# A change to a kernel

A Trainium2 kernel in raw Bass. Each change is traced through the code before it is run; then its result is given, and at the end why.

## The inputs

From the reference program:

~~~python
kernel_name = 'mk_xattn_ffn_d1_seqx_r4_c6ec25'
~~~

The reference program's inputs, by name, type and shape:

~~~text
x: float32 [16, 128, 256]
ctx_1024: float32 [16, 128, 256]
L0_xattn_wqg: float32 [256]
L0_xattn_bqg: float32 [256]
L0_xattn_wkg: float32 [256]
L0_xattn_bkg: float32 [256]
L0_xattn_wvg: float32 [256]
L0_xattn_bvg: float32 [256]
L0_xattn_wql: float32 [256]
L0_xattn_bql: float32 [256]
L0_xattn_wkl: float32 [256]
L0_xattn_bkl: float32 [256]
L0_xattn_wvl: float32 [256]
L0_xattn_bvl: float32 [256]
L0_xattn_wp: float32 [256]
L0_xattn_bp: float32 [256]
L0_ffn_gate_w: float32 [256, 8]
L0_ffn_w1: float32 [8, 256, 1024]
L0_ffn_b1: float32 [8, 1024]
L0_ffn_w2: float32 [8, 1024, 256]
L0_ffn_b2: float32 [8, 256]
~~~

## The kernel

This version passes the check below. Parts that the changes do not touch are left out, as marked.

~~~python
from contextlib import ExitStack
import concourse.bass as bass
from concourse import mybir
ALU = mybir.AluOpType
ACT = mybir.ActivationFunctionType
AX = mybir.AxisListType
F32 = mybir.dt.float32
I32 = mybir.dt.int32
BF16 = mybir.dt.bfloat16
F16 = mybir.dt.float16
P = 128
EPS = 1e-5
BIG = 3.0e38
def after(eng, sem, value):
    if not isinstance(value, int) or value > 0:
        eng.wait_ge(sem, value)
def run_steps(eng, first, last, steady_from, steady_to, step):
    for i in range(first, steady_from):
        step(i, i)
    pairs = (steady_to - steady_from) // 2
    with eng.Fori(0, pairs) as pair:
        for u in range(2):
            step(pair * 2 + (steady_from + u), steady_from + u)
    for i in range(steady_from + 2 * pairs, last):
        step(i, i)
def xattn_moe_kernel(nc, x, ctx_in, wqg, bqg, wkg, bkg, wvg, bvg, wql, bql, wkl, bkl, wvl, bvl, wp, bp,
                     gate_w, w1, b1, w2, b2, out):
    T, _, D = x.shape
    E, _, F = w1.shape
    C = D // P
    FC = F // P
    NH = 4
    HD = D // NH
    TOKENS = T * P
    NB = 2 * TOKENS // P + E - 1
    ROWS = TOKENS + P
    SCALE = float(D) ** -0.5
    GROUPS = 4
    TG = T // GROUPS
    xn_dram = nc.dram_tensor("xn_rows", (ROWS, D + E), F32, kind="Internal").ap()
    acc_dram = nc.dram_tensor("acc_rows", (ROWS, D), F32, kind="Internal").ap()
    out_rows = out.rearrange("b s d -> (b s) d")
    with ExitStack() as ctx:
        def sb(name, shape, dt=F32):
            return ctx.enter_context(nc.sbuf_tensor(name, shape, dt))
        def sem(name):
            return ctx.enter_context(nc.semaphore(name))
        W1 = sb("W1", [P, E, C, F])
        W2 = sb("W2", [P, E, FC, D])
        X = sb("X", [P, T, D])
        XW = X[:, :, :].rearrange("p t d -> p (t d)")\
            .rearrange("p (n c f) -> p n c f", n=2, c=C)
        CX = sb("CX", [P, 2, NH, 2, HD])
        def carver(whole):
            used = [0]
            def piece(*shape):
                n = 1
                for s in shape:
                    n *= s
                a = whole[:, used[0]:used[0] + n]
                used[0] += n
                names = "abcd"[:len(shape)]
                return a.rearrange(f"p ({' '.join(names)}) -> p {' '.join(names)}", **dict(zip(names, shape)))
            return piece
        shared = sb("shared", [P, 30 * D])
        att = carver(shared)
        rout = carver(shared)
        exs = carver(shared)
        QW = att(2, D)
        QB = att(2, D)
        KW = att(2, D)
        KB = att(2, D)
        BP = att(D)
        ident = sb("ident", [P, P])
        ones = sb("ones", [P, P], BF16)
        notri = sb("notri", [P, P], BF16)
        vrows = sb("vrows", [NH * 2 + C, P])
        vcols = sb("vcols", [P, NH * 2 + C])
        b2rows = sb("b2rows", [E, D])
# ... lines 80 to 82 left out
        b1T = sb("b1T", [P, E * FC])
        GW = sb("GW", [P, C, E])
        half = sb("half", [P, 1])
# ... lines 86 to 95 left out
        rsum = sb("rsum", [P, 2, 4])
        rinv = sb("rinv", [P, 2, 4])
        rw = sb("rw", [P, 2, 4])
        aT = att(C, P)
        vT = att(2, NH, P)
        xn = sb("xn", [P, 2, D])
        xnT = sb("xnT", [P, C, P])
# ... lines 103 to 138 left out
        V = rout(2 * T * NB // 2)[:, :].bitcast(F16).rearrange("p (t b) -> p t b", b=NB)
# ... lines 140 to 143 left out
        gix = sb("gix", [P, 2], I32)
        six = sb("six", [P, 2], I32)
        XG = exs(2, D + E)
        XT = exs(2, C, P)
        hb = exs(FC, P)
        hT = exs(2, FC, P)
        Y = exs(2, D)
        B2 = sb("B2", [3, E, D], BF16)
        ones3 = sb("ones3", [3, P], BF16)
        ps = [ctx.enter_context(nc.psum_tensor(f"bank{n}", [P, 512], F32)) for n in range(8)]
# ... lines 154 to 159 left out
        pMisc = ps[6][:, T * E:3 * T * E]
        pTok = ps[7][:, 0:NB]
        pHT = [[ps[2 * n + m][:, :].rearrange("p (c n) -> p c n", n=P) for m in range(2)] for n in range(2)]
        pY = [ps[4][:, 0:D], ps[5][:, 0:D]]
        pGT = ps[6][:, 0:D].rearrange("p (c n) -> p c n", c=C)
        x_in = [sem(f"x_in{g}") for g in range(GROUPS)]
        c_in = [sem(f"c_in{n}") for n in range(2)]
        kc_in, qc_in, bp_in, v_in, w_in = sem("kc_in"), sem("qc_in"), sem("bp_in"), sem("v_in"), sem("w_in")
# ... lines 168 to 174 left out
        made = sem("made")
        zeroed = sem("zeroed")
        kscaled = sem("kscaled")
        vtr, vcopied = sem("vtr"), sem("vcopied")
        st1a, st1, rsa, rs_ok = sem("st1a"), sem("st1"), sem("rsa"), sem("rs_ok")
        qmul, q_ok, kmul, k_ok, xb_ok = sem("qmul"), sem("q_ok"), sem("kmul"), sem("k_ok"), sem("xb_ok")
        s_ok, max_ok, exp_ok, inv_ok, rw_ok, pr_ok = (sem("s_ok"), sem("max_ok"), sem("exp_ok"), sem("inv_ok"),
                                                      sem("rw_ok"), sem("pr_ok"))
# ... lines 183 to 191 left out
        comb_mul, comb_ok, comb_out, v_ok = sem("comb_mul"), sem("comb_ok"), sem("comb_out"), sem("v_ok")
        gix_ok, six_ok = sem("gix_ok"), sem("six_ok")
        xg_ok = [sem(f"xg_ok{n}") for n in range(2)]
        got_w = sem("got_w")
        gt_ok, gts_ok, h_ok, hb_ok, gelu_ok, y_ok, ys_ok, added = (
            sem("gt_ok"), sem("gts_ok"), sem("h_ok"), sem("hb_ok"), sem("gelu_ok"), sem("y_ok"), sem("ys_ok"),
            sem("added"))
        MADE = 14
        RS_FIRST = -3
        A_FIRST, A_LAST = -4, T + 4
        A_FROM, A_TO = 4, T - 4
        B_LAST = NB + 2
        B_FROM, B_TO = 3, NB - 2
        B_TO -= (B_TO - B_FROM) % 2
        assert (A_TO - A_FROM) % 2 == 0
        def tile_on(i):
            return not isinstance(i, int) or 0 <= i < T
        def block_on(i):
            return not isinstance(i, int) or 0 <= i < NB
        def group_loaded(eng, sems, t):
            if isinstance(t, int):
                eng.wait_ge(sems[t // TG], 16)
            else:
                for s in sems:
                    eng.wait_ge(s, 16)
        block = ctx.enter_context(nc.Block())
        @block.sync
        def _(sp):
            def load_group(dst, src, g, s):
                sp.dma_start(dst[:, g * TG:(g + 1) * TG, :],
                             src[g * TG:(g + 1) * TG].rearrange("t p d -> p t d")).then_inc(s, 16)
            def load_ctx(t, n):
                for r in range(2):
                    sp.dma_start(CX[:, n, :, r, :], ctx_in[bass.ds(t, 1)].rearrange("a p (h e) -> p (a h) e", e=HD))\
                      .then_inc(c_in[n], 16)
            load_group(X, x, 0, x_in[0])
            load_ctx(0, 0)
            for dst, srcs in ((KW, (wkg, wkl)), (KB, (bkg, bkl))):
                for n, src in enumerate(srcs):
                    sp.dma_start(dst[:, n, :], src.partition_broadcast(P)).then_inc(kc_in, 16)
            load_ctx(1, 1)
            load_group(X, x, 1, x_in[1])
            sp.dma_start(BP[:, :], bp.partition_broadcast(P)).then_inc(bp_in, 16)
            for g in range(2, GROUPS):
                load_group(X, x, g, x_in[g])
            sp.wait_ge(zeroed, 1)
            sp.dma_start(xn_dram[TOKENS:ROWS, :], pr.rearrange("p n a d -> p (n a d)")[:, 0:D + E]).then_inc(zero_out, 16)
            sp.dma_start(acc_dram[TOKENS:ROWS, :], pr[:, 0].rearrange("p a d -> p (a d)")).then_inc(zero_out, 16)
            def tiles(i, u):
                t = i + 4
                if tile_on(t) and not (isinstance(t, int) and t < 2):
                    sp.wait_ge(k_ok, t - 1)
                    sp.wait_ge(ct_ok, t - 1)
                    load_ctx(t, u % 2)
                t = i - 1
                if tile_on(t):
                    sp.wait_ge(x1_ok, t + 1)
                    sp.dma_start(acc_dram[bass.ds(t * P, P), :], X[:, bass.ds(t, 1), :].rearrange("p a d -> p (a d)"))\
                      .then_inc(x1_out, 16)
                t, n = i - 2, u % 2
                if tile_on(t):
                    sp.wait_ge(xn_ok, t + 1)
                    sp.dma_start(xn_dram[bass.ds(t * P, P), 0:D], xn[:, n, :]).then_inc(xn_out[n], 16)
                j = i
                if tile_on(j):
                    sp.dma_start(W1[:, :, :, :].rearrange("p e c f -> p (e c) f")[:, bass.ds(j, 1), :]
                                 .rearrange("p a f -> p (a f)"),
                                 w1.rearrange("e (c p) f -> (e c) p f", p=P)[bass.ds(j, 1)]
                                 .rearrange("a p f -> p (a f)")).then_inc(w_in, 16)
                    sp.dma_start(W2[:, :, :, :].rearrange("p e (h c) d -> p (e h) c d", h=2)[:, bass.ds(j, 1)]
                                 .rearrange("p a c d -> p (a c) d"),
                                 w2.rearrange("e (h c p) d -> (e h) p c d", h=2, p=P)[bass.ds(j, 1)]
                                 .rearrange("a p c d -> p (a c) d")).then_inc(w_in, 16)
            run_steps(sp, -2, T + 2, A_FROM, A_TO, tiles)
            sp.wait_ge(comb_ok, 1)
            sp.dma_start(xn_dram[0:TOKENS, D:D + E].rearrange("(t p) e -> p t e", p=P), comb).then_inc(comb_out, 16)
            sp.wait_ge(expert_ok, 1)
            sp.wait_ge(x1_out, 16 * T)
            sp.wait_ge(w_in, 16 * 2 * T)
            def stage(b, n):
                if block_on(b):
                    e = sp.value_load(expert[0:1, bass.ds(b, 1)], min_val=0, max_val=E - 1)
                    after(sp, h_ok, 2 * (b - 1))
                    if isinstance(b, int) and b == 1:
                        sp.wait_ge(xg_ok[0], 16)
                    sp.dma_start(XW[:, n], W1[:, bass.ds(e, 1)].rearrange("p a c f -> p (a c) f"))\
                      .then_inc(w1s_in[n], 16)
            run_steps(sp, 0, NB, B_FROM, B_TO, lambda i, u: stage(i, u % 2))
            TH = TG // 2
            sp.wait_ge(added, 16 * NB)
            for g in range(2 * GROUPS):
                rows = slice(g * TH * P, (g + 1) * TH * P)
                sp.dma_start(X[:, g * TH:(g + 1) * TH, :], acc_dram[rows, :].rearrange("(t p) d -> p t d", p=P))\
                  .then_inc(acc_in[g], 16)
            sp.wait_ge(res_out, 16 * 2 * GROUPS)
        @block.gpsimd
        def _(pool):
# ... lines 289 to 291 left out
            pool.memset(pr, 0.0).then_inc(zeroed, 1)
            pool.memset(half[:, :], -0.5).then_inc(made, 1)
            pool.memset(eps[:, :], EPS).then_inc(made, 1)
            pool.memset(ident[:, :], 0.0).then_inc(made, 1)
            pool.memset(ones[:, :], 1.0).then_inc(made, 1)
            pool.wait_ge(made, 4)
            pool.affine_select(out=ident[:, :], in_=ident[:, :], compare_op=ALU.not_equal, fill=1.0, base=0,
                               pattern=[[-1, P]], channel_multiplier=1).then_inc(made, 1)
            pool.memset(notri[:, :], 0.0).then_inc(zeroed, 1)
            pool.wait_ge(zeroed, 2)
            pool.affine_select(out=notri[:, :], in_=notri[:, :], compare_op=ALU.is_ge, fill=-1.0, base=-1,
                               pattern=[[1, P]], channel_multiplier=-1).then_inc(made, 1)
            pool.iota(iotaB128[:, :], pattern=[[P, NB]], base=0, channel_multiplier=0,
                      allow_small_or_imprecise_dtypes=True).then_inc(made, 1)
            pool.iota(iotaE[:, :], pattern=[[1, E]], base=-E, channel_multiplier=0,
                      allow_small_or_imprecise_dtypes=True).then_inc(made, 1)
            pool.iota(iotaB[:, :], pattern=[[1, NB]], base=0, channel_multiplier=0,
                      allow_small_or_imprecise_dtypes=True).then_inc(made, 1)
            pool.iota(iotaR[:, :], pattern=[[1, P]], base=0, channel_multiplier=0,
                      allow_small_or_imprecise_dtypes=True).then_inc(made, 1)
            pool.iota(tokid[:, :], pattern=[[P, T]], base=-TOKENS, channel_multiplier=1,
                      allow_small_or_imprecise_dtypes=True).then_inc(made, 1)
            pool.iota(slotno[:, :], pattern=[[0, 1]], base=0, channel_multiplier=1,
                      allow_small_or_imprecise_dtypes=True).then_inc(made, 1)
            pool.memset(onesE[:, :], 1.0).then_inc(made, 1)
            pool.memset(ones3[:, :], 1.0).then_inc(made, 1)
            pool.memset(segm[:, :, :], 1.0).then_inc(zeroed, 1)
            pool.wait_ge(zeroed, 3)
            pool.memset(segm[:, :, 0:1], 0.0).then_inc(zeroed, 1)
            def attention(i, u):
# ... lines 322 to 338 left out
                if tile_on(t):
# ... lines 340 to 343 left out
                    pool.tensor_tensor(k[:, n].rearrange("p g (h e) -> p g h e", e=HD), c,
                                       KW.rearrange("p g (h e) -> p g h e", e=HD), ALU.mult).then_inc(kmul, 1)
                    pool.wait_ge(kmul, t + 1)
                    pool.tensor_tensor(k[:, n], k[:, n], KB[:, :, :], ALU.add).then_inc(k_ok, 1)
                t = i
                if tile_on(t):
                    xt = X[:, bass.ds(t, 1), :].rearrange("p a d -> p (a d)")
                    pool.wait_ge(q_ok, t + 1)
                    pool.wait_ge(bp_in, 16)
                    pool.tensor_tensor(xt, xt, BP[:, :], ALU.add).then_inc(xb_ok, 1)
            run_steps(pool, A_FIRST, A_LAST, A_FROM, A_TO, attention)
            def by_expert(a):
                return a.rearrange("p (t o) -> p t o", o=1).broadcast_to([P, T, E])
            pool.wait_ge(w_ok, 2)
            pool.tensor_tensor(comb, mk[0], by_expert(wk2[:, 0, :]), ALU.mult).then_inc(comb_mul, 1)
            pool.tensor_tensor(combB, mk[1], by_expert(wk2[:, 1, :]), ALU.mult).then_inc(comb_mul, 1)
            pool.wait_ge(comb_mul, 2)
            pool.tensor_tensor(comb, comb, combB, ALU.add).then_inc(comb_ok, 1)
            for n in range(2):
                pool.wait_ge(ohb_ok, 1)
# ... lines 364 to 369 left out
            pool.wait_ge(xn_out[0], 16 * (T // 2))
            def experts(i, u):
                b, n = i + 2, u % 2
                if block_on(b):
                    after(pool, xg_ok[n], 8 * (b - n))
                    pool.tensor_copy(gix[:, n:n + 1], row_of[:, bass.ds(b, 1)]).then_inc(gix_ok, 1)
                    pool.wait_ge(xn_out[1], 16 * (T // 2))
                    pool.wait_ge(gix_ok, b + 1)
                    after(pool, gt_ok, b - 1)
                    after(pool, got_w, b - 1)
                    pool.sem_inc(waited_pool, 1)
                    pool.indirect_dma_start(out=XG[:, n, :], out_offset=None, in_=xn_dram,
                                            in_offset=bass.IndirectOffsetOnAxis(ap=gix[:, n:n + 1], axis=0))\
                        .then_inc(xg_ok[n], 16)
                b, n = i - 2, u % 2
                if block_on(b):
                    after(pool, added, 16 * b)
                    pool.tensor_copy(six[:, n:n + 1], row_of[:, bass.ds(b, 1)]).then_inc(six_ok, 1)
                    pool.wait_ge(x1_out, 16 * T)
                    pool.wait_ge(six_ok, b + 1)
                    pool.wait_ge(ys_ok, b + 1)
                    pool.sem_inc(waited_pool, 1)
                    pool.indirect_dma_start(out=acc_dram,
                                            out_offset=bass.IndirectOffsetOnAxis(ap=six[:, n:n + 1], axis=0),
                                            in_=Y[:, n, :], in_offset=None, compute_op=ALU.add,
                                            bounds_check=ROWS - 1, oob_is_err=True).then_inc(added, 16)
            run_steps(pool, -2, B_LAST, B_FROM, B_TO, experts)
        @block.scalar
        def _(act):
            for r, (wv, bv) in enumerate(((wvg, bvg), (wvl, bvl))):
                for m, src in enumerate((wv, bv)):
                    act.dma_start(vrows[m * NH:(m + 1) * NH, r * HD:(r + 1) * HD], src.rearrange("(h e) -> h e", e=HD))\
                       .then_inc(v_in, 16)
            act.dma_start(vrows[2 * NH:2 * NH + C, :], wp.rearrange("(c p) -> c p", p=P)).then_inc(v_in, 16)
            act.dma_start(b1rows[:, :], b1.rearrange("e (c p) -> (e c) p", p=P)).then_inc(v_in, 16)
            act.dma_start(GW[:, :, :], gate_w.rearrange("(c p) e -> p c e", p=P)).then_inc(v_in, 16)
            act.dma_start(b2rows[:, :], b2).then_inc(b2_in, 16)
            act.wait_ge(vtr, 2)
            act.activation(vcols[:, :], pMisc[:, 0:2 * NH + C], ACT.Copy).then_inc(vcopied, 1)
            act.activation(b1T[:, :], pMisc[:, 64:64 + E * FC], ACT.Copy).then_inc(vcopied, 1)
            act.wait_ge(vcopied, 2)
            act.activation(vcols[:, 2 * NH:], vcols[:, 2 * NH:], ACT.Copy, scale=2.0).then_inc(vcopied, 1)
            def attention(i, u):
                t = i - 1
                if tile_on(t):
                    act.wait_ge(at_ok, t + 1)
                    after(act, o_ok, t)
                    act.activation(aT, pAT, ACT.Copy).then_inc(as_ok, 1)
                t, n = i, u % 2
                if tile_on(t):
                    act.wait_ge(max_ok, t + 1)
                    after(act, pr_ok, t - 1)
                    for a in range(4):
                        act.activation(ex[:, n, a, :], pS[n][:, a // 2, a % 2, :], ACT.Exp, bias=nmax[:, n, a:a + 1],
                                       accum_out=rsum[:, n, a:a + 1]).then_inc(exp_ok, 1)
                t = i - 3
                if tile_on(t):
                    act.wait_ge(xt_ok, t + 1)
                    after(act, l_ok, t)
                    act.activation(xnT[:, :, :], pXT, ACT.Copy).then_inc(xts_ok, 1)
                t, n = i + 1, (u + 1) % 2
                if tile_on(t):
                    act.wait_ge(ct_ok, t + 1)
                    after(act, o_ok, t - 1)
                    for h in range(NH):
                        act.activation(vT[:, n, h, :], pCT[n][:, h, :], ACT.Identity,
                                       bias=vcols[:, NH + h:NH + h + 1], scale=vcols[:, h:h + 1]).then_inc(vt_ok, 1)
            run_steps(act, A_FIRST, A_LAST, A_FROM, A_TO, attention)
            act.wait_ge(b2_cut, 5)
            for r in range(3):
                act.dma_start(B2[r:r + 1, :, :], b2part[:, r, :]).then_inc(b2_placed, 16)
            act.wait_ge(gap_ok, 1)
            act.activation(ew, sel, ACT.Exp).then_inc(gate_exp, 1)
            def experts(i, u):
                b, n = i, u % 2
                if block_on(b):
                    after(act, y_ok, b - 1)
                    for m in range(2):
                        act.wait_ge(hb_ok, 2 * b + (m + 1))
                        act.activation(hT[:, n, 4 * m:4 * m + 4, :], hb[:, 4 * m:4 * m + 4, :], ACT.Gelu)\
                           .then_inc(gelu_ok, 1)
            run_steps(act, 0, B_LAST, B_FROM, B_TO, experts)
            TH = TG // 2
            for g in range(2 * GROUPS):
                rows = slice(g * TH * P, (g + 1) * TH * P)
                act.wait_ge(acc_in[g], 16)
                act.dma_start(out_rows[rows, :].rearrange("(t p) d -> p t d", p=P), X[:, g * TH:(g + 1) * TH, :])\
                   .then_inc(res_out, 16)
        @block.vector
        def _(dve):
            dve.wait_ge(kc_in, 16 * 4)
            dve.tensor_scalar(KW[:, :, :], KW[:, :, :], SCALE, None, ALU.mult).then_inc(kscaled, 1)
            dve.tensor_scalar(KB[:, :, :], KB[:, :, :], SCALE, None, ALU.mult).then_inc(kscaled, 1)
            def attention(i, u):
                t, n = i, u % 2
                if tile_on(t):
# ... lines 466 to 505 left out
                if tile_on(t):
# ... lines 507 to 515 left out
                    dve.tensor_tensor(pr[:, n], ex[:, n],
                                      rw[:, n, :].rearrange("p (a b) -> p a b", b=1).broadcast_to([P, 4, HD]),
                                      ALU.mult).then_inc(pr_ok, 1)
                t, n = i - 1, u % 2
                if tile_on(t):
                    xt = X[:, bass.ds(t, 1), :].rearrange("p a d -> p (a d)")
                    dve.wait_ge(xb_ok, t + 1)
                    dve.wait_ge(o_ok, t + 1)
                    dve.tensor_tensor(xt, pO, xt, ALU.add).then_inc(x1_ok, 1)
                    dve.wait_ge(x1_ok, t + 1)
                    after(dve, st2, t)
# ... lines 527 to 530 left out
                    after(dve, rsa, t + (1 - RS_FIRST))
                    dve.sem_inc(waited_dve, 1)
                    dve.bn_aggr(mv[:, n, 1, :], st6[:, 1, :]).then_inc(st2, 1)
            run_steps(dve, A_FIRST, A_LAST, A_FROM, A_TO, attention)
            dve.wait_ge(b2_in, 16)
            cuts = [0]
            def cut(ins):
                ins.then_inc(b2_cut, 1)
                cuts[0] += 1
                dve.wait_ge(b2_cut, cuts[0])
# ... lines 541 to 546 left out
            def chain(ins):
                ins.then_inc(route, 1)
                steps[0] += 1
                dve.wait_ge(route, steps[0])
            def over_e(a):
                return a.rearrange("p (t o) -> p t o", o=1).broadcast_to([P, T, E])
# ... lines 553 to 601 left out
            for h in range(N2 // 4):
                dve.tensor_tensor(ohR[:, 4 * h:4 * h + 4, :],
                                  iotaR[:, :].rearrange("p (o s) -> p o s", o=1).broadcast_to([P, 4, P]),
                                  slots[:, 4 * h:4 * h + 4].broadcast_to([P, 4, P]), ALU.is_equal).then_inc(ohr_ok, 1)
                if h == 1:
                    chain(dve.tensor_tensor(cmpb, iotaB128[:, :].rearrange("p (b o) -> p b o", o=1)
# ... lines 608 to 610 left out
                    chain(dve.tensor_reduce(ebf[:, :], cmpb, AX.X, ALU.add))
                    dve.tensor_scalar(expert[:, :], ebf[:, :], float(E - 1), None, ALU.min).then_inc(expert_ok, 1)
            dve.wait_ge(table_mm, N2)
            chain(dve.tensor_scalar(tv[:, :], pTok, 0.0, slotno[:, 0:1], ALU.is_ge, ALU.mult))
            dve.scalar_tensor_tensor(out=row_of[:, :], in0=pTok, scalar=float(TOKENS), in1=tv[:, :],
                                     op0=ALU.add, op1=ALU.add).then_inc(tok_ok, 1)
            dve.wait_ge(tok_ok, 1)
            dve.wait_ge(expert_ok, 1)
            def experts(i, u):
                b, n = i + 1, (u + 1) % 2
                if block_on(b):
                    dve.wait_ge(gt_ok, b + 1)
                    after(dve, h_ok, 2 * (b - 1))
                    dve.tensor_copy(XT[:, n], pGT).then_inc(gts_ok, 1)
                b, n = i, u % 2
                if block_on(b):
                    e = dve.value_load(expert[0:1, bass.ds(b, 1)], min_val=0, max_val=E - 1)
                    after(dve, ys_ok, b - 1)
                    dve.wait_ge(xg_ok[n], 8 * (b + 2 - n))
                    dve.tensor_copy(w_of[:, n:n + 1], XG[:, n, bass.ds(e + D, 1)]).then_inc(got_w, 1)
                    for m in range(2):
                        dve.wait_ge(h_ok, 2 * b + (m + 1))
                        after(dve, gelu_ok, 2 * b + (m - 1) if not isinstance(b, int) else 2 * b + m - 1)
                        dve.tensor_tensor(hb[:, 4 * m:4 * m + 4, :], pHT[n][m],
                                          b1T[:, bass.ds(e * FC + 4 * m, 4)].rearrange("p (c o) -> p c o", o=1)
                                          .broadcast_to([P, 4, P]), ALU.add).then_inc(hb_ok, 1)
                b, n = i - 1, (u - 1) % 2
                if block_on(b):
                    dve.wait_ge(y_ok, b + 1)
                    after(dve, added, 16 * (b - 1))
                    dve.wait_ge(got_w, b + 1)
                    dve.tensor_scalar(Y[:, n, :], pY[n], w_of[:, n:n + 1], None, ALU.mult).then_inc(ys_ok, 1)
            run_steps(dve, -1, B_LAST, B_FROM, B_TO, experts)
        @block.tensor
        def _(pe):
            pe.wait_ge(made, MADE)
            pe.wait_ge(v_in, 16 * 7)
            pe.transpose(pMisc[:, 0:2 * NH + C], vrows[:, :], ident[0:2 * NH + C, 0:2 * NH + C]).then_inc(vtr, 1)
            pe.transpose(pMisc[:, 64:64 + E * FC], b1rows[:, :], ident[0:E * FC, 0:E * FC]).then_inc(vtr, 1)
            def attention(i, u):
                t, n = i + 1, (u + 1) % 2
                if tile_on(t):
# ... lines 653 to 655 left out
                    for c in range(C):
                        for g in range(2):
                            for h in range(2):
                                ch = slice(c * P + h * HD, c * P + (h + 1) * HD)
                                mm = pe.matmul(pS[n][h * HD:(h + 1) * HD, c, g, :], q[:, n, g, ch], k[:, n, g, ch],
                                               start=True, stop=True)
                    mm.then_inc(s_ok, 1)
                t, n = i + 2, u % 2
                if tile_on(t):
# ... lines 665 to 678 left out
                if tile_on(t):
# ... lines 680 to 682 left out
                    for h in range(NH):
                        mm = pe.matmul(pO[:, h * HD:(h + 1) * HD], vT[:, n, h, :],
                                       aT[:, h // 2, (h % 2) * HD:(h % 2 + 1) * HD], start=True, stop=True)
                    mm.then_inc(o_ok, 1)
                t = i - 4
                if tile_on(t):
                    pe.wait_ge(xts_ok, t + 1)
                    for c in range(C):
                        mm = pe.matmul(pL[:, bass.ds(t, 1), :].rearrange("p a e -> p (a e)"), xnT[:, c, :], GW[:, c, :],
                                       start=(c == 0), stop=(c == C - 1))
                    mm.then_inc(l_ok, 1)
                t, n = i, u % 2
                if tile_on(t):
                    pe.wait_ge(pr_ok, t + 1)
                    after(pe, as_ok, t)
                    for c in range(C):
                        mm = pe.transpose(pAT[:, c, :], pr[:, n, 2 * c:2 * c + 2, :].rearrange("p g e -> p (g e)"),
                                          ident[:, :])
                    mm.then_inc(at_ok, 1)
            run_steps(pe, A_FIRST, A_LAST, A_FROM, A_TO, attention)
            pe.wait_ge(mask_ok, 1)
            pe.matmul(pMisc[:, 0:T * E], notri[:, :], chosen[:, :], start=True, stop=True)
            pe.matmul(pMisc[:, T * E:2 * T * E], ones[:, :], chosen[:, :], start=True, stop=True).then_inc(rank_ok, 1)
            for t in range(2 * T):
                pe.wait_ge(ohr_ok, t // 4 + 1)
                pe.wait_ge(v_ok, t // T + 1)
                pe.matmul(pTok, ohR[:, t, :], V[:, t, :], start=(t == 0), stop=(t == 2 * T - 1)).then_inc(table_mm, 1)
            pe.wait_ge(w_in, 16 * 2 * T)
            pe.wait_ge(b2_placed, 16 * 3)
            pe.wait_ge(expert_ok, 1)
            def experts(i, u):
                b, n = i + 1, (u + 1) % 2
                if block_on(b):
                    pe.wait_ge(xg_ok[n], 8 * (b + 2 - n))
                    after(pe, gts_ok, b)
                    for c in range(C):
                        mm = pe.transpose(pGT[:, c, :], XG[:, n, c * P:(c + 1) * P], ident[:, :])
                    mm.then_inc(gt_ok, 1)
                b, n = i, u % 2
                if block_on(b):
                    pe.wait_ge(w1s_in[n], 8 * (b + 2 - n))
                    pe.wait_ge(gts_ok, b + 1)
                    after(pe, hb_ok, 2 * (b - 1))
                    for m in range(2):
                        for f in range(4 * m, 4 * m + 4):
                            for c in range(C):
                                mm = pe.matmul(pHT[n][m][:, f % 4, :], XW[:, n, c, f * P:(f + 1) * P], XT[:, n, c, :],
                                               start=(c == 0), stop=(c == C - 1))
                        mm.then_inc(h_ok, 1)
                b, n = i - 1, (u - 1) % 2
                if block_on(b):
                    e = pe.value_load(expert[0:1, bass.ds(b, 1)], min_val=0, max_val=E - 1)
                    pe.wait_ge(gelu_ok, 2 * (b + 1))
                    after(pe, ys_ok, b - 1)
                    for f in range(FC):
                        pe.matmul(pY[n], hT[:, n, f, :], W2[:, bass.ds(e, 1), f, :].rearrange("p a d -> p (a d)"),
                                  start=(f == 0), stop=False)
                    pe.matmul(pY[n], ones3[:, :], B2[:, bass.ds(e, 1), :].rearrange("p a d -> p (a d)"),
                              start=False, stop=True).then_inc(y_ok, 1)
            run_steps(pe, -1, B_LAST, B_FROM, B_TO, experts)
_INS = ["x", "ctx_1024", "L0_xattn_wqg", "L0_xattn_bqg", "L0_xattn_wkg", "L0_xattn_bkg", "L0_xattn_wvg", "L0_xattn_bvg",
        "L0_xattn_wql", "L0_xattn_bql", "L0_xattn_wkl", "L0_xattn_bkl", "L0_xattn_wvl", "L0_xattn_bvl", "L0_xattn_wp",
        "L0_xattn_bp", "L0_ffn_gate_w", "L0_ffn_w1", "L0_ffn_b1", "L0_ffn_w2", "L0_ffn_b2"]
def kernel(**inputs):
# ... lines 747 to 752 left out
    for name in _INS:
        a = _np.ascontiguousarray(inputs[name])
        arrays[f"in_{name}"] = a
        args.append(nc.dram_tensor(f"in_{name}", a.shape, _mybir.dt.from_np(a.dtype), kind="ExternalInput").ap())
    args.append(nc.dram_tensor("out_0", inputs["x"].shape, _mybir.dt.float32, kind="ExternalOutput").ap())
# ... lines 758 to 761 left out
~~~

## The check

Each version is built for the chip and then run in the instruction-level simulator with its race detector on. The run must end, and the outputs must be finite and agree with the reference within bounds. A version can fail by a data race, a semaphore race, a deadlock, NaN or inf, wrong values, a read of memory that it has not written, or a refusal by the build. The simulator fills memory that was never written with NaN and refuses most reads of bytes that still belong to an earlier tile.

## Change 1, to the kernel above

~~~diff
--- before.py
+++ after.py
@@ -14,14 +14,16 @@
 def after(eng, sem, value):
     if not isinstance(value, int) or value > 0:
         eng.wait_ge(sem, value)
-def run_steps(eng, first, last, steady_from, steady_to, step):
-    for i in range(first, steady_from):
-        step(i, i)
-    pairs = (steady_to - steady_from) // 2
-    with eng.Fori(0, pairs) as pair:
-        for u in range(2):
-            step(pair * 2 + (steady_from + u), steady_from + u)
-    for i in range(steady_from + 2 * pairs, last):
+def run_steps(eng, first, last, steady, step):
+    i = first
+    for begin, end in steady:
+        for i in range(i, begin):
+            step(i, i)
+        with eng.Fori(0, (end - begin) // 2) as pair:
+            for u in (begin, begin + 1):
+                step(pair * 2 + u, u)
+        i = end
+    for i in range(i, last):
         step(i, i)
 def xattn_moe_kernel(nc, x, ctx_in, wqg, bqg, wkg, bkg, wvg, bvg, wql, bql, wkl, bkl, wvl, bvl, wp, bp,
                      gate_w, w1, b1, w2, b2, out):
@@ -35,6 +37,8 @@
     NB = 2 * TOKENS // P + E - 1
     ROWS = TOKENS + P
     SCALE = float(D) ** -0.5
+    XSCALE = 256.0
+    WSCALE = 2.0 ** 14
     GROUPS = 4
     TG = T // GROUPS
     xn_dram = nc.dram_tensor("xn_rows", (ROWS, D + E), F32, kind="Internal").ap()
@@ -45,11 +49,18 @@
             return ctx.enter_context(nc.sbuf_tensor(name, shape, dt))
         def sem(name):
             return ctx.enter_context(nc.semaphore(name))
-        W1 = sb("W1", [P, E, C, F])
+        W1 = sb("W1", [P, E, C, 2, F], F16)
         W2 = sb("W2", [P, E, FC, D])
+        W1in = W2[:, :, :, :].rearrange("p e c d -> p e (c d)")\
+            .rearrange("p e (c f) -> p e c f", f=F)
+        w1sq = sb("w1sq", [P, E, C])
+        w1sum = sb("w1sum", [P, E])
+        w1pow2 = sb("w1pow2", [P, E])
+        w1scale = sb("w1scale", [P, E])
+        h_unscale = sb("h_unscale", [P, E])
         X = sb("X", [P, T, D])
-        XW = X[:, :, :].rearrange("p t d -> p (t d)")\
-            .rearrange("p (n c f) -> p n c f", n=2, c=C)
+        XW = X[:, :, :].rearrange("p t d -> p (t d)").bitcast(F16)\
+            .rearrange("p (n c r f) -> p n c r f", n=2, c=C, r=2)
         CX = sb("CX", [P, 2, NH, 2, HD])
         def carver(whole):
             used = [0]
@@ -73,6 +84,7 @@
         BP = att(D)
         ident = sb("ident", [P, P])
         ones = sb("ones", [P, P], BF16)
+        ones32 = sb("ones32", [P, P])
         notri = sb("notri", [P, P], BF16)
         vrows = sb("vrows", [NH * 2 + C, P])
         vcols = sb("vcols", [P, NH * 2 + C])
@@ -96,6 +108,7 @@
         rsum = sb("rsum", [P, 2, 4])
         rinv = sb("rinv", [P, 2, 4])
         rw = sb("rw", [P, 2, 4])
+        squares = att(F // 2)[:, :].bitcast(BF16)
         aT = att(C, P)
         vT = att(2, NH, P)
         xn = sb("xn", [P, 2, D])
@@ -144,7 +157,7 @@
         gix = sb("gix", [P, 2], I32)
         six = sb("six", [P, 2], I32)
         XG = exs(2, D + E)
-        XT = exs(2, C, P)
+        XT = exs(2 * C * P)[:, :].bitcast(F16).rearrange("p (n r c t) -> p n r c t", n=2, r=2, c=C)
         hb = exs(FC, P)
         hT = exs(2, FC, P)
         Y = exs(2, D)
@@ -176,6 +189,10 @@
         zeroed = sem("zeroed")
         kscaled = sem("kscaled")
         vtr, vcopied = sem("vtr"), sem("vcopied")
+        w1_in = [sem(f"w1_in{e}") for e in range(E)]
+        sq_ok, sqsum_ok, wsum_ok, wpow_ok, scale_step, scale_ok = (
+            sem("sq_ok"), sem("sqsum_ok"), sem("wsum_ok"), sem("wpow_ok"), sem("scale_step"), sem("scale_ok"))
+        high_ok, low_ok = sem("high_ok"), sem("low_ok")
         st1a, st1, rsa, rs_ok = sem("st1a"), sem("st1"), sem("rsa"), sem("rs_ok")
         qmul, q_ok, kmul, k_ok, xb_ok = sem("qmul"), sem("q_ok"), sem("kmul"), sem("k_ok"), sem("xb_ok")
         s_ok, max_ok, exp_ok, inv_ok, rw_ok, pr_ok = (sem("s_ok"), sem("max_ok"), sem("exp_ok"), sem("inv_ok"),
@@ -192,20 +209,27 @@
         comb_mul, comb_ok, comb_out, v_ok = sem("comb_mul"), sem("comb_ok"), sem("comb_out"), sem("v_ok")
         gix_ok, six_ok = sem("gix_ok"), sem("six_ok")
         xg_ok = [sem(f"xg_ok{n}") for n in range(2)]
-        got_w = sem("got_w")
+        got_w, xh_ok = sem("got_w"), sem("xh_ok")
         gt_ok, gts_ok, h_ok, hb_ok, gelu_ok, y_ok, ys_ok, added = (
             sem("gt_ok"), sem("gts_ok"), sem("h_ok"), sem("hb_ok"), sem("gelu_ok"), sem("y_ok"), sem("ys_ok"),
             sem("added"))
-        MADE = 14
+        MADE = 15
         RS_FIRST = -3
         A_FIRST, A_LAST = -4, T + 4
-        A_FROM, A_TO = 4, T - 4
+        STEADY = ((4, E), (E, T - 4))
         B_LAST = NB + 2
         B_FROM, B_TO = 3, NB - 2
         B_TO -= (B_TO - B_FROM) % 2
-        assert (A_TO - A_FROM) % 2 == 0
+        B_STEADY = ((B_FROM, B_TO),)
         def tile_on(i):
             return not isinstance(i, int) or 0 <= i < T
+        def squares_on(u):
+            return 0 <= u < E
+        def cut_on(u):
+            return E <= u < 2 * E
+        def w1_loaded(eng, e):
+            for s in ([w1_in[e]] if isinstance(e, int) else w1_in):
+                eng.wait_ge(s, 16)
         def block_on(i):
             return not isinstance(i, int) or 0 <= i < NB
         def group_loaded(eng, sems, t):
@@ -252,31 +276,29 @@
                 if tile_on(t):
                     sp.wait_ge(xn_ok, t + 1)
                     sp.dma_start(xn_dram[bass.ds(t * P, P), 0:D], xn[:, n, :]).then_inc(xn_out[n], 16)
-                j = i
-                if tile_on(j):
-                    sp.dma_start(W1[:, :, :, :].rearrange("p e c f -> p (e c) f")[:, bass.ds(j, 1), :]
-                                 .rearrange("p a f -> p (a f)"),
-                                 w1.rearrange("e (c p) f -> (e c) p f", p=P)[bass.ds(j, 1)]
-                                 .rearrange("a p f -> p (a f)")).then_inc(w_in, 16)
-                    sp.dma_start(W2[:, :, :, :].rearrange("p e (h c) d -> p (e h) c d", h=2)[:, bass.ds(j, 1)]
-                                 .rearrange("p a c d -> p (a c) d"),
-                                 w2.rearrange("e (h c p) d -> (e h) p c d", h=2, p=P)[bass.ds(j, 1)]
-                                 .rearrange("a p c d -> p (a c) d")).then_inc(w_in, 16)
-            run_steps(sp, -2, T + 2, A_FROM, A_TO, tiles)
+                e = i + 4
+                if isinstance(e, int) and 0 <= e < E:
+                    sp.dma_start(W1in[:, e], w1[e].rearrange("(c p) f -> p c f", p=P)).then_inc(w1_in[e], 16)
+                e = i - 12
+                if isinstance(e, int) and 0 <= e < E:
+                    sp.wait_ge(low_ok, C * (e + 1))
+                    sp.dma_start(W2[:, e], w2[e].rearrange("(c p) d -> p c d", p=P)).then_inc(w_in, 16)
+            run_steps(sp, -4, E, STEADY[:1], tiles)
+            run_steps(sp, E, T + 4, STEADY[1:], tiles)
             sp.wait_ge(comb_ok, 1)
             sp.dma_start(xn_dram[0:TOKENS, D:D + E].rearrange("(t p) e -> p t e", p=P), comb).then_inc(comb_out, 16)
             sp.wait_ge(expert_ok, 1)
             sp.wait_ge(x1_out, 16 * T)
-            sp.wait_ge(w_in, 16 * 2 * T)
+            sp.wait_ge(low_ok, C * E)
             def stage(b, n):
                 if block_on(b):
                     e = sp.value_load(expert[0:1, bass.ds(b, 1)], min_val=0, max_val=E - 1)
                     after(sp, h_ok, 2 * (b - 1))
                     if isinstance(b, int) and b == 1:
                         sp.wait_ge(xg_ok[0], 16)
-                    sp.dma_start(XW[:, n], W1[:, bass.ds(e, 1)].rearrange("p a c f -> p (a c) f"))\
+                    sp.dma_start(XW[:, n], W1[:, bass.ds(e, 1)].rearrange("p a c r f -> p (a c) r f"))\
                       .then_inc(w1s_in[n], 16)
-            run_steps(sp, 0, NB, B_FROM, B_TO, lambda i, u: stage(i, u % 2))
+            run_steps(sp, 0, NB, B_STEADY, lambda i, u: stage(i, u % 2))
             TH = TG // 2
             sp.wait_ge(added, 16 * NB)
             for g in range(2 * GROUPS):
@@ -294,7 +316,8 @@
             pool.memset(eps[:, :], EPS).then_inc(made, 1)
             pool.memset(ident[:, :], 0.0).then_inc(made, 1)
             pool.memset(ones[:, :], 1.0).then_inc(made, 1)
-            pool.wait_ge(made, 4)
+            pool.memset(ones32[:, :], 1.0).then_inc(made, 1)
+            pool.wait_ge(made, 5)
             pool.affine_select(out=ident[:, :], in_=ident[:, :], compare_op=ALU.not_equal, fill=1.0, base=0,
                                pattern=[[-1, P]], channel_multiplier=1).then_inc(made, 1)
             pool.memset(notri[:, :], 0.0).then_inc(zeroed, 1)
@@ -351,7 +374,10 @@
                     pool.wait_ge(q_ok, t + 1)
                     pool.wait_ge(bp_in, 16)
                     pool.tensor_tensor(xt, xt, BP[:, :], ALU.add).then_inc(xb_ok, 1)
-            run_steps(pool, A_FIRST, A_LAST, A_FROM, A_TO, attention)
+            run_steps(pool, A_FIRST, E, STEADY[:1], attention)
+            pool.wait_ge(wsum_ok, 1)
+            pool.tensor_tensor(w1pow2[:, :], w1sum[:, :], half[:, :].broadcast_to([P, E]), ALU.pow).then_inc(wpow_ok, 1)
+            run_steps(pool, E, A_LAST, STEADY[1:], attention)
             def by_expert(a):
                 return a.rearrange("p (t o) -> p t o", o=1).broadcast_to([P, T, E])
             pool.wait_ge(w_ok, 2)
@@ -393,7 +419,7 @@
                                             out_offset=bass.IndirectOffsetOnAxis(ap=six[:, n:n + 1], axis=0),
                                             in_=Y[:, n, :], in_offset=None, compute_op=ALU.add,
                                             bounds_check=ROWS - 1, oob_is_err=True).then_inc(added, 16)
-            run_steps(pool, -2, B_LAST, B_FROM, B_TO, experts)
+            run_steps(pool, -2, B_LAST, B_STEADY, experts)
         @block.scalar
         def _(act):
             for r, (wv, bv) in enumerate(((wvg, bvg), (wvl, bvl))):
@@ -422,6 +448,19 @@
                     for a in range(4):
                         act.activation(ex[:, n, a, :], pS[n][:, a // 2, a % 2, :], ACT.Exp, bias=nmax[:, n, a:a + 1],
                                        accum_out=rsum[:, n, a:a + 1]).then_inc(exp_ok, 1)
+                if squares_on(u):
+                    w1_loaded(act, i)
+                    for c in range(C):
+                        after(act, sq_ok, C * i + c)
+                        act.activation(squares, W1in[:, bass.ds(i, 1), c, :].rearrange("p a f -> p (a f)"), ACT.Square,
+                                       accum_out=w1sq[:, bass.ds(i, 1), c]).then_inc(sq_ok, 1)
+                if cut_on(u):
+                    e = i - E
+                    act.wait_ge(scale_ok, 2)
+                    for c in range(C):
+                        act.activation(W1[:, bass.ds(e, 1), c, 0, :].rearrange("p a f -> p (a f)"),
+                                       W1in[:, bass.ds(e, 1), c, :].rearrange("p a f -> p (a f)"), ACT.Copy,
+                                       scale=w1scale[:, bass.ds(e, 1)]).then_inc(high_ok, 1)
                 t = i - 3
                 if tile_on(t):
                     act.wait_ge(xt_ok, t + 1)
@@ -434,13 +473,19 @@
                     for h in range(NH):
                         act.activation(vT[:, n, h, :], pCT[n][:, h, :], ACT.Identity,
                                        bias=vcols[:, NH + h:NH + h + 1], scale=vcols[:, h:h + 1]).then_inc(vt_ok, 1)
-            run_steps(act, A_FIRST, A_LAST, A_FROM, A_TO, attention)
+            run_steps(act, A_FIRST, E, STEADY[:1], attention)
+            run_steps(act, E, A_LAST, STEADY[1:], attention)
             act.wait_ge(b2_cut, 5)
             for r in range(3):
                 act.dma_start(B2[r:r + 1, :, :], b2part[:, r, :]).then_inc(b2_placed, 16)
             act.wait_ge(gap_ok, 1)
             act.activation(ew, sel, ACT.Exp).then_inc(gate_exp, 1)
             def experts(i, u):
+                b, n = i + 1, (u + 1) % 2
+                if block_on(b):
+                    act.wait_ge(gt_ok, b + 1)
+                    after(act, h_ok, 2 * (b - 1))
+                    act.activation(XT[:, n, 0], pGT, ACT.Copy, scale=XSCALE).then_inc(xh_ok, 1)
                 b, n = i, u % 2
                 if block_on(b):
                     after(act, y_ok, b - 1)
@@ -448,7 +493,7 @@
                         act.wait_ge(hb_ok, 2 * b + (m + 1))
                         act.activation(hT[:, n, 4 * m:4 * m + 4, :], hb[:, 4 * m:4 * m + 4, :], ACT.Gelu)\
                            .then_inc(gelu_ok, 1)
-            run_steps(act, 0, B_LAST, B_FROM, B_TO, experts)
+            run_steps(act, -1, B_LAST, B_STEADY, experts)
             TH = TG // 2
             for g in range(2 * GROUPS):
                 rows = slice(g * TH * P, (g + 1) * TH * P)
@@ -531,7 +576,27 @@
                     after(dve, rsa, t + (1 - RS_FIRST))
                     dve.sem_inc(waited_dve, 1)
                     dve.bn_aggr(mv[:, n, 1, :], st6[:, 1, :]).then_inc(st2, 1)
-            run_steps(dve, A_FIRST, A_LAST, A_FROM, A_TO, attention)
+                if cut_on(u):
+                    e = i - E
+                    for c in range(C):
+                        dve.wait_ge(high_ok, C * e + (c + 1))
+                        dve.scalar_tensor_tensor(out=W1[:, bass.ds(e, 1), c, 1, :].rearrange("p a f -> p (a f)"),
+                                                 in0=W1in[:, bass.ds(e, 1), c, :].rearrange("p a f -> p (a f)"),
+                                                 scalar=w1scale[:, bass.ds(e, 1)],
+                                                 in1=W1[:, bass.ds(e, 1), c, 0, :].rearrange("p a f -> p (a f)"),
+                                                 op0=ALU.mult, op1=ALU.subtract).then_inc(low_ok, 1)
+            run_steps(dve, A_FIRST, E, STEADY[:1], attention)
+            dve.wait_ge(sqsum_ok, 1)
+            dve.tensor_scalar(w1sum[:, :], pMisc[:, 0:E], 1e-30, None, ALU.max).then_inc(wsum_ok, 1)
+            dve.wait_ge(wpow_ok, 1)
+            power, undone = w1pow2[:, :].bitcast(I32), h_unscale[:, :].bitcast(I32)
+            dve.tensor_scalar(power, power, 0x7F800000, None, ALU.bitwise_and).then_inc(scale_step, 1)
+            dve.wait_ge(scale_step, 1)
+            dve.tensor_scalar(undone, power, -1.0, float(0x7F000000), ALU.mult, ALU.add).then_inc(scale_step, 1)
+            dve.tensor_scalar(w1scale[:, :], w1pow2[:, :], WSCALE, None, ALU.mult).then_inc(scale_ok, 1)
+            dve.wait_ge(scale_step, 2)
+            dve.tensor_scalar(h_unscale[:, :], h_unscale[:, :], 1.0 / (WSCALE * XSCALE), None, ALU.mult)               .then_inc(scale_ok, 1)
+            run_steps(dve, E, A_LAST, STEADY[1:], attention)
             dve.wait_ge(b2_in, 16)
             cuts = [0]
             def cut(ins):
@@ -619,9 +684,10 @@
             def experts(i, u):
                 b, n = i + 1, (u + 1) % 2
                 if block_on(b):
-                    dve.wait_ge(gt_ok, b + 1)
+                    dve.wait_ge(xh_ok, b + 1)
                     after(dve, h_ok, 2 * (b - 1))
-                    dve.tensor_copy(XT[:, n], pGT).then_inc(gts_ok, 1)
+                    dve.scalar_tensor_tensor(out=XT[:, n, 1], in0=pGT, scalar=XSCALE, in1=XT[:, n, 0],
+                                             op0=ALU.mult, op1=ALU.subtract).then_inc(gts_ok, 1)
                 b, n = i, u % 2
                 if block_on(b):
                     e = dve.value_load(expert[0:1, bass.ds(b, 1)], min_val=0, max_val=E - 1)
@@ -631,16 +697,18 @@
                     for m in range(2):
                         dve.wait_ge(h_ok, 2 * b + (m + 1))
                         after(dve, gelu_ok, 2 * b + (m - 1) if not isinstance(b, int) else 2 * b + m - 1)
-                        dve.tensor_tensor(hb[:, 4 * m:4 * m + 4, :], pHT[n][m],
-                                          b1T[:, bass.ds(e * FC + 4 * m, 4)].rearrange("p (c o) -> p c o", o=1)
-                                          .broadcast_to([P, 4, P]), ALU.add).then_inc(hb_ok, 1)
+                        dve.scalar_tensor_tensor(out=hb[:, 4 * m:4 * m + 4, :], in0=pHT[n][m],
+                                                 scalar=h_unscale[:, bass.ds(e, 1)],
+                                                 in1=b1T[:, bass.ds(e * FC + 4 * m, 4)]
+                                                 .rearrange("p (c o) -> p c o", o=1).broadcast_to([P, 4, P]),
+                                                 op0=ALU.mult, op1=ALU.add).then_inc(hb_ok, 1)
                 b, n = i - 1, (u - 1) % 2
                 if block_on(b):
                     dve.wait_ge(y_ok, b + 1)
                     after(dve, added, 16 * (b - 1))
                     dve.wait_ge(got_w, b + 1)
                     dve.tensor_scalar(Y[:, n, :], pY[n], w_of[:, n:n + 1], None, ALU.mult).then_inc(ys_ok, 1)
-            run_steps(dve, -1, B_LAST, B_FROM, B_TO, experts)
+            run_steps(dve, -1, B_LAST, B_STEADY, experts)
         @block.tensor
         def _(pe):
             pe.wait_ge(made, MADE)
@@ -699,7 +767,13 @@
                         mm = pe.transpose(pAT[:, c, :], pr[:, n, 2 * c:2 * c + 2, :].rearrange("p g e -> p (g e)"),
                                           ident[:, :])
                     mm.then_inc(at_ok, 1)
-            run_steps(pe, A_FIRST, A_LAST, A_FROM, A_TO, attention)
+            run_steps(pe, A_FIRST, E, STEADY[:1], attention)
+            pe.wait_ge(sq_ok, C * E)
+            for c in range(C):
+                mm = pe.matmul(pMisc[:, 0:E], ones32[:, :], w1sq[:, :, c], start=(c == 0), stop=(c == C - 1))
+            mm.then_inc(sqsum_ok, 1)
+            pe.wait_ge(wsum_ok, 1)
+            run_steps(pe, E, A_LAST, STEADY[1:], attention)
             pe.wait_ge(mask_ok, 1)
             pe.matmul(pMisc[:, 0:T * E], notri[:, :], chosen[:, :], start=True, stop=True)
             pe.matmul(pMisc[:, T * E:2 * T * E], ones[:, :], chosen[:, :], start=True, stop=True).then_inc(rank_ok, 1)
@@ -707,7 +781,7 @@
                 pe.wait_ge(ohr_ok, t // 4 + 1)
                 pe.wait_ge(v_ok, t // T + 1)
                 pe.matmul(pTok, ohR[:, t, :], V[:, t, :], start=(t == 0), stop=(t == 2 * T - 1)).then_inc(table_mm, 1)
-            pe.wait_ge(w_in, 16 * 2 * T)
+            pe.wait_ge(w_in, 16 * E)
             pe.wait_ge(b2_placed, 16 * 3)
             pe.wait_ge(expert_ok, 1)
             def experts(i, u):
@@ -726,8 +800,10 @@
                     for m in range(2):
                         for f in range(4 * m, 4 * m + 4):
                             for c in range(C):
-                                mm = pe.matmul(pHT[n][m][:, f % 4, :], XW[:, n, c, f * P:(f + 1) * P], XT[:, n, c, :],
-                                               start=(c == 0), stop=(c == C - 1))
+                                for w, x in ((0, 0), (0, 1), (1, 0)):
+                                    mm = pe.matmul(pHT[n][m][:, f % 4, :], XW[:, n, c, w, f * P:(f + 1) * P],
+                                                   XT[:, n, x, c, :], start=(c == 0 and w == 0 and x == 0),
+                                                   stop=(c == C - 1 and w == 1))
                         mm.then_inc(h_ok, 1)
                 b, n = i - 1, (u - 1) % 2
                 if block_on(b):
@@ -739,7 +815,7 @@
                                   start=(f == 0), stop=False)
                     pe.matmul(pY[n], ones3[:, :], B2[:, bass.ds(e, 1), :].rearrange("p a d -> p (a d)"),
                               start=False, stop=True).then_inc(y_ok, 1)
-            run_steps(pe, -1, B_LAST, B_FROM, B_TO, experts)
+            run_steps(pe, -1, B_LAST, B_STEADY, experts)
 _INS = ["x", "ctx_1024", "L0_xattn_wqg", "L0_xattn_bqg", "L0_xattn_wkg", "L0_xattn_bkg", "L0_xattn_wvg", "L0_xattn_bvg",
         "L0_xattn_wql", "L0_xattn_bql", "L0_xattn_wkl", "L0_xattn_bkl", "L0_xattn_wvl", "L0_xattn_bvl", "L0_xattn_wp",
         "L0_xattn_bp", "L0_ffn_gate_w", "L0_ffn_w1", "L0_ffn_b1", "L0_ffn_w2", "L0_ffn_b2"]
~~~

### Trace

1. Diff inventory.
- `run_steps` takes a tuple of steady ranges.
- W1 becomes F16 `[P, E, C, 2, F]`. `W1in` is an fp32 view over W2. New tiles are w1sq, w1sum, w1pow2, w1scale, h_unscale and ones32. `XW` and `XT` become F16 views.
- `squares` is carved from `att`. New semaphores are w1_in[e], sq_ok, sqsum_ok, wsum_ok, wpow_ok, scale_step, scale_ok, high_ok, low_ok and xh_ok. MADE becomes 15.
- sp: w1 goes to W1in early, and w2 goes to W2 late behind low_ok. pool: ones32 and a pow at the midpoint. act: squares, high cuts and XT high parts. dve: scales, low parts and the unscale. pe: a column sum into pMisc and three products per weight chunk.
- Attention is partly left out, and so are the PSUM layout lines 154 to 159. Nothing is guessed at there.

2. Sizes. The old loads walk `(e c)` and `(e h)` with h=2 over T steps, and hb slices give FC=8, so F=1024, C=2, D=256 and E=T/2. `e = i - 12` with last T+4 must cover E, which fits T=16, E=8, NB=39. W1 was 8·2·1024·4 = 65536 B and is now 8·2·2·1024·2 = 65536 B. W1in has 2·1024 words per expert, equal to W2's 8·256. XW has 8192 halves = 2·2·2·1024. XT has 1024 halves = 2·2·2·128. The other growth is under 1 KiB. `squares` adds 512 words to the 30·D carve; part of that carve is hidden, so its total cannot be formed.

3. Does `run_steps` visit each index once? For STEADY[:1]=((4,8),) and first=-4, it runs -4..3 as ints, two pairs give 4..7, then i=8 and range(8,8) is empty. For ((8,12),) from 8, range(8,8) is empty, the pairs give 8..11, then 12..19. The parity of u stays i's parity. B_STEADY is (3,37): 0..2 (or from -1 or -2), 17 pairs, then the tail. Every index runs exactly once.

4. sp loads. `e = i + 4` as an int at i=-4..3 loads experts 0..7. The new trips i=-4 and -3 would load ctx tiles 0 and 1, but `t < 2` skips them. In the loops i is dynamic, so both isinstance tests are false. For i=12..19, `e = i - 12` is 0..7 behind `low_ok >= C*(e+1)`, which is 2..16. The pe wait `16 * E` matches eight DMAs.

5. Can the W2 load overwrite a W1in still in use? The dve low part is the last reader of W1in[e], and low_ok 2(e+1) covers its two chunks. It waited `high_ok, C * e + (c + 1)`, so act's read is finished, and act's squares came before it. The W1in load is ordered with all of them through w1_in. Closed.

6. act squares. i=0..3 wait w1_in[i]; i=4..7 wait all eight. sp's last load is at i=3, which waits k_ok 6, ct_ok 6, x1_ok 3 and xn_ok 2. Visible act work needed for x1 of tile 2 includes Exp of tile 2 (act i=2), aT of tile 2 (act i=3) and vT of tile 2 (act i=1), all before act's i=4 squares. The writers of xn are hidden. The output `squares` is reused, and `after(act, sq_ok, C * i + c)` waits out each preceding write: 0 skipped, then 1, up to 15. Accumulator outputs are separate fp32 columns.

7. Do the midpoint waits form a cycle? pe after its i=7 waits sq_ok 16. act reaches the second square of i=7 after at_ok 7 (pe i=6) and max_ok 8 (needs s_ok 8, pe i=6). dve must finish i=7: x1 of tile 6 needs o_ok 7. act's vT at i=7 waits o_ok 7 too. pe computes `at` for tile i last, and act copies aT of tile i-1 at its i, so the pe product for tile 6 falls in pe i=7, before the barrier. xb_ok 7 is pool i=6, and rsa 10 counts from -3 to 6. pe then gives sqsum, dve gives wsum, pool (after its i=7) gives wpow, and dve continues. pool's k offset is hidden, but scores for tile i+1 at pe i are not held back by the barrier for the first eight trips. The printed lines show no cycle.

8. pMisc use. The columns are 128:384 of bank 6. The earlier vcols and b1T readers on act finished before the squares, and sq_ok orders pe after them. The sum over c uses start at c=0 and stop at c=1. The PSUM page of the Trainium skill says two engines may not touch one bank and quadrant together; pe waits wsum_ok before any later matmul, so dve's read is alone against pe. start clears only bits, and any tile's logits group is complete by then, so its data stay.

9. Scale arithmetic. w1sum is the sum of squares, at least 1e-30, and pow by -0.5 gives 1/norm. Does the mask work? `bitwise_and` on an I32 view with integer 0x7F800000 keeps the exponent: the skill's page on DVE scalars says bit-vector mode takes an immediate as raw bits. `power * -1.0 + 0x7F000000` uses fp32, but both terms are multiples of 2^23 below 2^31, hence exact; exponent 254-e is the reciprocal power. scale_step 1 and 2 separate the dependent writes. w1scale = 2^k·2^14 keeps every weight at or below 2^14, inside fp16. h_unscale carries 2^-22·2^-k, matching XSCALE·WSCALE = 2^22.

10. Cuts. act waits scale_ok 2 at i=8. dve reads w1scale after high_ok, which act raised only after scale_ok 2, so dve's own writes are finished, h_unscale included. The two cut loops cover u 8..15, e=0..7. Act's Copy takes a pointer scale: the ScalarE page allows scale as a per-partition operand. The low part subtracts the rounded fp16 high value: legal SBUF operands starting at partition 0.

11. Staging. sp waits low_ok 16 before reading W1; all high writes precede through dve's waits. W1 to XW are both F16 with shape `[P, 2, 2, 1024]`. x1_out still protects X.

12. Experts. act i writes XT high for b=i+1 after gt_ok b+1 and h_ok 2(b-1), which ends the reads of block b-2. dve waits xh_ok, reads pGT and raises gts_ok; pe waits gts_ok b before the next transpose, so bank 6 is used by one engine at a time. Trip -1: pe transposes block 0, act high, dve low. Trip 3: act needs gt_ok 5 from the first part of pe's trip 3, which needs gts_ok 4 from dve's trip 2; then pe's h gives hb, then gelu. The last trip with NB=39 off skips the new part. No cycle. Does the earlier-writing act clash with rout tiles in `shared`? gt_ok 1 follows the gather through row_of and pe's table matmuls, the same gate dve had before.

13. The products: start at (c0,0,0), stop at c=1, w=1, the last of three. Only low·low is dropped, about 2^-22. x after normalisation is at most 16, times 256 = 4096, in range. bias add after unscale matches the former sum.

14. pool memsets: half, eps, ident, ones, ones32 are five, matching `made, 5`; ten more reach 15. pow reads half after that wait.

15. Weighing. No fault was reached. The riskiest new access is the W2 DMA over the W1in view, closed by `sp.wait_ge(low_ok, C * (e + 1))`. The remaining doubts are the midpoint barrier against hidden offsets and the hidden part of the `att` carve. The forecast is a pass.

Verdict before the run: it passes the check (chance of passing: 80 in 100).

### Result

The version passed the check.

## Why change 1 passed

A near version failed with a data race:

~~~text
PsumBankConflict: PSUM bank conflict (core 0): PE WRITE(bank6) and the earlier DVE READ(bank6) both use PSUM bank 6, partitions 0-31, and nothing orders them: the earlier instruction is DVE instruction #106 and engine PE is only synchronized with DVE instructions through #103.
[cut]
~~~

From that version to this one:

~~~diff
--- before.py
+++ after.py
@@ -773,4 +773,5 @@
                 mm = pe.matmul(pMisc[:, 0:E], ones32[:, :], w1sq[:, :, c], start=(c == 0), stop=(c == C - 1))
             mm.then_inc(sqsum_ok, 1)
+            pe.wait_ge(wsum_ok, 1)
             run_steps(pe, E, A_LAST, STEADY[1:], attention)
             pe.wait_ge(mask_ok, 1)
~~~

The easiest place to break is PSUM bank 6 after the column sum. PE writes `pMisc[:, 0:E]`, raises `sqsum_ok`, and DVE reads those columns with `dve.tensor_scalar(w1sum[:, :], pMisc[:, 0:E], ...)`, raising `wsum_ok`. PE's own program order does not wait for that read. The line that does is `pe.wait_ge(wsum_ok, 1)`, ahead of PE's second `run_steps`.

The near version differs by that line alone. Its message names a PE write to bank 6 against an earlier DVE read of bank 6, with nothing ordering them. The read is likely the `w1sum` one. The write is likely the logits matmul into `pL`: `pMisc` begins at column `T * E` of bank 6, which leaves 128 columns before it, but the line that places `pL` is left out. That matmul waits only `xts_ok` in the printed lines. The first one after the column sum is for tile 4, at PE's i = 8; ACT writes its `xnT` at i = 7, before ACT's first `act.wait_ge(scale_ok, 2)`, so no printed wait of ACT's ties that one to the `w1sum` read.

Disjoint columns do not help. The rule comes from the message and from the Trainium skill's PSUM page: accesses by two engines are to be guarded by bank and quadrant, not address. That page says a collision raises an error on the chip and corrupts reads; this near version on a chip is not run.

The trace in hindsight. The forecast was right. Step 8 decided it: it placed `pMisc` in bank 6, columns 128 to 384, and closed the DVE read with PE's wait on `wsum_ok`, the line the near version lacks.

Step 7 is short in one count: "for the first eight trips". PE runs i = -4 to 7 before the barrier, which is 12 trips. Step 7 also guessed that "the pe product for tile 6 falls in pe i=7", since the index of that block is left out; the pass settles that the midpoint waits form no cycle in the simulator. Step 2 left the total of the `att` carve open, and the passing build settles that it fits.

To carry over. When a change puts a matmul result into a PSUM bank that the same engine goes on writing, check that PE waits, directly or through another engine, for the reader's completion before its next write to that bank and quadrant, even at other columns, unless the reader itself waits for that write.
